# A change to a kernel

A Trainium2 kernel in raw Bass. Each change is traced through the code before it is run; then its result is given, and at the end why.

## The reference

~~~python
import numpy as np
import jax
import jax.numpy as jnp
def _softmax(x, axis=-1):
    return jax.nn.softmax(x, axis=axis)
def _gelu(x):
    return jax.nn.gelu(x, approximate=True)
def _silu(x):
    return jax.nn.silu(x)
def _sigmoid(x):
    return jax.nn.sigmoid(x)
def _layernorm(x, axis=-1, eps=1e-05):
    m = jnp.mean(x, axis=axis, keepdims=True)
    v = jnp.var(x, axis=axis, keepdims=True)
    return (x - m) / jnp.sqrt(v + eps)
def _scatter_add(tgt, idx, src, axis=0):
    return tgt.at[idx].add(src)
def _segment_sum(src, seg, n):
    return jax.ops.segment_sum(src, seg, n)
kernel_name = 'mk_recurrent_d1_jaxref_r8_e8dd9a'
def setup_inputs(seed: int=0):
    np.random.seed(seed)
    _w = jnp.asarray
    def _L0_attn_setup():
        import jax, jax.numpy as jnp
        import numpy as np
        N_EMBD = 128
        N_ATTN = 128
        N_HEAD = 16
        N_LAYER = 12
        LAYER_ID = 5
        CTX = 256
        BATCH = 8
        HEAD_SIZE = N_ATTN // N_HEAD
        K_CLAMP = 60.0
        K_EPS = 1e-16
        def _time_decay_init():
            first = 1
            f1 = 3.0 + (LAYER_ID - first) / (N_LAYER - 1 - first) * (1.2 - 3.0)
            f2 = 0.65 + (LAYER_ID - first) / (N_LAYER - 1 - first) * (0.4 - 0.65)
            if LAYER_ID == first:
                f1 += 0.5
            if LAYER_ID == N_LAYER - 2:
                f2 = 0.4
            if LAYER_ID == N_LAYER - 1:
                f2 = 0.37
            h = np.arange(N_HEAD, dtype=np.float64)
            decay_speed = np.power(f2, h / (N_HEAD - 1) * 7) * f1
            return np.log(decay_speed).astype(np.float32)[:, None]
        key = jax.random.key(seed)
        ks = jax.random.split(key, 5)
        x = jax.random.normal(ks[0], (BATCH, CTX, N_EMBD), dtype=jnp.float32)
        tm = np.ones((1, 1, N_EMBD), dtype=np.float32)
        tm[0, 0, :N_EMBD // 2] = 0.0
        scale = 0.02
        return {'x': x, 'time_decay': jnp.asarray(_time_decay_init()), 'time_first': jnp.full((N_HEAD, 1), np.log(0.3), dtype=jnp.float32), 'time_mix': jnp.asarray(tm), 'Wk': jax.random.normal(ks[1], (N_ATTN, N_EMBD), dtype=jnp.float32) * scale, 'Wv': jax.random.normal(ks[2], (N_ATTN, N_EMBD), dtype=jnp.float32) * scale, 'Wr': jax.random.normal(ks[3], (N_ATTN, N_EMBD), dtype=jnp.float32) * scale, 'Wo': jax.random.normal(ks[4], (N_EMBD, N_ATTN), dtype=jnp.float32) * scale}
    _L0_attn_in = _L0_attn_setup()
    def _L0_ffn_setup():
        import jax, jax.numpy as jnp
        import numpy as np
        B, T, D, H, E = (4, 256, 128, 512, 8)
        key = jax.random.key(seed)
        ks = jax.random.split(key, 7)
        x = jax.random.normal(ks[0], (B, T, D), dtype=jnp.float32)
        Wg = jax.random.normal(ks[1], (D, E), dtype=jnp.float32) / np.sqrt(D)
        bg = jax.random.normal(ks[2], (E,), dtype=jnp.float32) * 0.01
        W1 = jax.random.normal(ks[3], (E, D, H), dtype=jnp.float32) / np.sqrt(D)
        b1 = jax.random.normal(ks[4], (E, H), dtype=jnp.float32) * 0.01
        W2 = jax.random.normal(ks[5], (E, H, D), dtype=jnp.float32) / np.sqrt(H)
        b2 = jax.random.normal(ks[6], (E, D), dtype=jnp.float32) * 0.01
        return {'x': x, 'Wg': Wg, 'bg': bg, 'W1': W1, 'b1': b1, 'W2': W2, 'b2': b2}
    _L0_ffn_in = _L0_ffn_setup()
    _d = {'L0_attn_x': _L0_attn_in['x'], 'L0_attn_time_decay': _L0_attn_in['time_decay'], 'L0_attn_time_first': _L0_attn_in['time_first'], 'L0_attn_time_mix': _L0_attn_in['time_mix'], 'L0_attn_Wk': _L0_attn_in['Wk'], 'L0_attn_Wv': _L0_attn_in['Wv'], 'L0_attn_Wr': _L0_attn_in['Wr'], 'L0_attn_Wo': _L0_attn_in['Wo'], 'L0_ffn_Wg': _L0_ffn_in['Wg'], 'L0_ffn_bg': _L0_ffn_in['bg'], 'L0_ffn_W1': _L0_ffn_in['W1'], 'L0_ffn_b1': _L0_ffn_in['b1'], 'L0_ffn_W2': _L0_ffn_in['W2'], 'L0_ffn_b2': _L0_ffn_in['b2']}
    _x0 = _d['L0_attn_x']
    _d['L0_attn_x'] = jax.random.normal(jax.random.fold_in(jax.random.key(seed), 1), (2, 2048, 128), dtype=_x0.dtype)
    del _x0
    return _d
def reference(L0_attn_x, L0_attn_time_decay, L0_attn_time_first, L0_attn_time_mix, L0_attn_Wk, L0_attn_Wv, L0_attn_Wr, L0_attn_Wo, L0_ffn_Wg, L0_ffn_bg, L0_ffn_W1, L0_ffn_b1, L0_ffn_W2, L0_ffn_b2):
    def _L0_attn_ref(x, time_decay, time_first, time_mix, Wk, Wv, Wr, Wo):
        import jax, jax.numpy as jnp
        import numpy as np
        N_EMBD = 128
        N_ATTN = 128
        N_HEAD = 16
        N_LAYER = 12
        LAYER_ID = 5
        CTX = 256
        BATCH = 8
        HEAD_SIZE = N_ATTN // N_HEAD
        K_CLAMP = 60.0
        K_EPS = 1e-16
        def _time_decay_init():
            first = 1
            f1 = 3.0 + (LAYER_ID - first) / (N_LAYER - 1 - first) * (1.2 - 3.0)
            f2 = 0.65 + (LAYER_ID - first) / (N_LAYER - 1 - first) * (0.4 - 0.65)
            if LAYER_ID == first:
                f1 += 0.5
            if LAYER_ID == N_LAYER - 2:
                f2 = 0.4
            if LAYER_ID == N_LAYER - 1:
                f2 = 0.37
            h = np.arange(N_HEAD, dtype=np.float64)
            decay_speed = np.power(f2, h / (N_HEAD - 1) * 7) * f1
            return np.log(decay_speed).astype(np.float32)[:, None]
        B, T, C = x.shape
        H = time_decay.shape[0]
        D = Wk.shape[0] // H
        xs = jnp.pad(x, ((0, 0), (1, 0), (0, 0)))[:, :T]
        xm = x * time_mix + xs * (1.0 - time_mix)
        k = jnp.exp(jnp.minimum(xm @ Wk.T, K_CLAMP))
        v = xm @ Wv.T
        r = xm @ Wr.T
        kv = k * v
        lag = jnp.arange(T)[:, None] - jnp.arange(T)[None, :]
        dec = jnp.exp(time_decay[:, 0])[:, None, None]
        e = jnp.exp(-dec * jnp.maximum(lag - 1, 0).astype(jnp.float32))
        Wm = jnp.where(lag >= 1, e, 0.0)
        Wm = jnp.where(lag == 0, jnp.exp(time_first[:, 0])[:, None, None], Wm)
        kh = k.reshape(B, T, H, D)
        kvh = kv.reshape(B, T, H, D)
        wkv = jnp.einsum('htu,buhd->bthd', Wm, kvh).reshape(B, T, H * D)
        sum_k = jnp.einsum('htu,buhd->bthd', Wm, kh).reshape(B, T, H * D) + K_EPS
        rwkv = jax.nn.sigmoid(r) * wkv / sum_k
        return rwkv @ Wo.T
    def _L0_ffn_ref(x, Wg, bg, W1, b1, W2, b2):
        import jax, jax.numpy as jnp
        import numpy as np
        B, T, D, H, E = (4, 256, 128, 512, 8)
        gate_scores = x @ Wg + bg
        top1 = jnp.argmax(gate_scores, axis=-1)
        onehot = jax.nn.one_hot(top1, Wg.shape[-1], dtype=x.dtype)
        h = jax.nn.relu(jnp.einsum('btd,edh->beth', x, W1) + b1[None, :, None, :])
        y = jnp.einsum('beth,ehd->betd', h, W2) + b2[None, :, None, :]
        out = jnp.einsum('betd,bte->btd', y, onehot)
        return out
    x = L0_attn_x
    xn = _layernorm(x, axis=-1)
    s = _L0_attn_ref(xn, L0_attn_time_decay, L0_attn_time_first, L0_attn_time_mix, L0_attn_Wk, L0_attn_Wv, L0_attn_Wr, L0_attn_Wo)
    g = _silu(_L0_ffn_ref(xn, L0_ffn_Wg, L0_ffn_bg, L0_ffn_W1, L0_ffn_b1, L0_ffn_W2, L0_ffn_b2))
    x = x + s * g
    return x
_drawn_inputs = setup_inputs
def setup_inputs(seed=0):
    import zlib
    import numpy as np
    out = dict(_drawn_inputs(seed))
    spreads = {'L0_attn_time_first': (-1.2039728164672852, 0.6)}
    factors = {'L0_attn_time_decay': 8.0,
     'L0_attn_time_mix': 8.0,
     'L0_attn_Wk': 8.0,
     'L0_attn_Wv': 8.0,
     'L0_attn_Wr': 8.0,
     'L0_attn_Wo': 8.0,
     'L0_ffn_Wg': 8.0,
     'L0_ffn_bg': 8.0,
     'L0_ffn_W1': 8.0,
     'L0_ffn_b1': 44.604,
     'L0_ffn_W2': 8.0,
     'L0_ffn_b2': 200.0}
    for name, (base, spread) in spreads.items():
        noise = np.random.default_rng([zlib.crc32(name.encode()), seed]).standard_normal(out[name].shape)
        drawn = base * np.exp(spread * noise) if base else spread * noise
        out[name] = jnp.asarray(drawn.astype(out[name].dtype))
    for name, factor in factors.items():
        out[name] = (out[name] * factor).astype(out[name].dtype)
    return out
~~~

## The kernel

This version passes the check below. Parts that the changes do not touch are left out, as marked.

~~~python
from contextlib import ExitStack
import concourse.bass as bass
from concourse import mybir
F32 = mybir.dt.float32
BF16 = mybir.dt.bfloat16
F16 = mybir.dt.float16
I32 = mybir.dt.int32
ALU = mybir.AluOpType
ACT = mybir.ActivationFunctionType
AX = mybir.AxisListType
P = 128
BATCH, T = 2, 2048
TOK = BATCH * T
NT = TOK // P
BLK = 512
TPB = BLK // P
NB = TOK // BLK
NBB = NB // BATCH
HEADS = 16
HEAD = P // HEADS
E = 8
HID = 512
HC = HID // P
RING = 8
SLOTS = NT + E - 1
TURNS = -(-SLOTS // RING)
NS = TURNS * RING
PROJECT_AFTER = 6
PROJECT_EVERY = 4
SPARE = NS * P
XLOADS = 8
STAT = 6
LN_EPS = 1e-5
K_EPS = 1e-16
K_CLAMP = 60.0
WARM_UP = 46
TAYLOR = 9
SMALL_DECAY = 0.5
ROUND = 12582912.0
HALF_STEP = 127.0 / 256.0
BQ = E * HC
BK = 3 * BQ
class Steps:
    def __init__(self, eng, sem):
        self.eng, self.sem, self.n = eng, sem, 0
    def link(self, ins, meanwhile=None):
        ins.then_inc(self.sem, 1)
        self.n = self.n + 1
        if meanwhile:
            meanwhile()
        self.eng.wait_ge(self.sem, self.n)
def mixture_kernel(nc, x, time_decay, time_first, time_mix, Wk, Wv, Wr, Wo, Wg, bg, W1, b1, W2, b2, out):
    ctx = ExitStack()
    with ctx:
        def sb(name, shape, dt=F32):
            return ctx.enter_context(nc.sbuf_tensor(name, shape, dt))
        def bank(name):
            return ctx.enter_context(nc.psum_tensor(name, [P, BLK], F32))
        def sem(name):
            return ctx.enter_context(nc.semaphore(name))
        xn_rows = nc.dram_tensor("xn_rows", [TOK, P], F32).ap()
        g_rows = nc.dram_tensor("g_rows", [TOK + SPARE, P], F32).ap()
# ... lines 63 to 66 left out
        xmT = sb("xmT", [P, TOK])
        kef = xmT
        kT = sb("kT", [P, TOK])
        vT = sb("vT", [P, TOK])
        rT = sb("rT", [P, TOK])
        g_sb = kT[:, :].rearrange("p (n d) -> p n d", d=P)
# ... lines 73 to 75 left out
        wT = sb("wT", [P, 4, P])
# ... lines 77 to 80 left out
        bias_nat = sb("bias_nat", [BK, 2, P])
# ... lines 82 to 84 left out
        b1T = sb("b1T", [P, BQ])
# ... lines 86 to 101 left out
        ident = sb("ident", [P, P])
# ... lines 103 to 105 left out
        eps = sb("eps", [P, 1])
        sqrt_eps = sb("sqrt_eps", [P, 1])
# ... lines 108 to 154 left out
        gout = [sb(f"gout{j}", [P, P]) for j in range(RING)]
# ... lines 156 to 160 left out
        rw = [xnT_f[:, m * BLK:(m + 1) * BLK] for m in range(2)]
        ohlo_f = ohlo[:, :, :].rearrange("p n s -> p (n s)").bitcast(F32)
        den, rden, num, signum = (ohlo_f[:, m * BLK:(m + 1) * BLK] for m in range(4))
        psX, psH0, psH1, psT0, psT1, psY, psS, psG = [bank(f"ps{i}") for i in range(8)]
        psH, psT = [psH0, psH1], [psT0, psT1]
        psXg, psYe = [psX, psT0], [psY, psT1]
        psK = [psY, psH0, psH1]
# ... lines 168 to 176 left out
        ld_bias = sem("ld_bias")
# ... lines 178 to 182 left out
        dve_step = sem("dve_step")
# ... lines 184 to 198 left out
        xnT_ready = sem("xnT_ready")
# ... lines 200 to 212 left out
        idx_ready = sem("idx_ready")
        experts_ready = sem("experts_ready")
        kvr_ps = sem("kvr_ps")
        kvr_out = sem("kvr_out")
# ... lines 217 to 221 left out
        b1T_ps = sem("b1T_ps")
        b1T_ready = sem("b1T_ready")
        hid_ps = sem("hid_ps")
        hid_ready = sem("hid_ready")
        y_ps = sem("y_ps")
        g_ready = sem("g_ready")
        k_capped = sem("k_capped")
        kef_ready = sem("kef_ready")
        k_ready = sem("k_ready")
        rw_ready = sem("rw_ready")
        s_ps = sem("s_ps")
        s_ready = sem("s_ready")
        g_loaded = [sem(f"g_loaded{c}") for c in range(NB)]
        prod_ready = sem("prod_ready")
        out_dve = sem("out_dve")
        stored = sem("stored")
        NCONST = 14
        KVR = [(w, c) for b in range(BATCH) for w in range(3) for c in range(b * NBB, (b + 1) * NBB)]
        AFTER_KVR = {pair: m + 1 for m, pair in enumerate(KVR)}
        x_v = x.rearrange("b (n p) d -> p (b n) d", p=P)
        out_v = out.rearrange("b (n p) d -> p (b n) d", p=P)
        xn_v = xn_rows.rearrange("(n p) d -> p n d", p=P)
        g_v = g_rows[0:TOK, :].rearrange("(n p) d -> p n d", p=P)
        HALF = NT // 2
        block = ctx.enter_context(nc.Block())
        @block.sync
        def _(sp):
            for j in range(XLOADS):
                tiles = slice(j * NT // XLOADS, (j + 1) * NT // XLOADS)
                sp.dma_start(x_sb[:, tiles, :], x_v[:, tiles, :]).then_inc(ld_x[j], 16)
            for t, w in enumerate((Wk, Wv, Wr, Wo)):
                sp.dma_start(wnat[:, t, :], w).then_inc(ld_proj, 16)
            sp.wait_ge(bias_clear, 1)
            for j in range(TPB):
                sp.dma_start(bgp[j * 32:j * 32 + E, :], bg.rearrange("(e o) -> e o", o=1)).then_inc(ld_bg, 16)
            for j in range(3):
                sp.dma_start(bias_nat[j * BQ:(j + 1) * BQ, 0, :],
                             b1.rearrange("e (c h) -> (e c) h", h=P)).then_inc(ld_bias, 16)
                sp.dma_start(bias_nat[j * BQ:j * BQ + E, 1, :], b2).then_inc(ld_bias, 16)
            sp.wait_ge(ld_small, 16 * 2)
            sp.wait_ge(ld_proj, 16 * 4)
            sp.wait_ge(ld_bias, 16 * 6)
            sp.dma_start(w1[:, :, :], W1.rearrange("e d h -> d e h")).then_inc(ld_w1, 16)
            sp.dma_start(w2[:, :, :], W2.rearrange("e (c p) d -> p (e c) d", p=P)).then_inc(ld_w2, 16)
            for b in range(BATCH):
                sp.wait_ge(xn_pool, NBB * (b + 1))
                sp.wait_ge(xn_dve, NBB * (b + 1))
                sp.wait_ge(xn_act, NBB * (b + 1))
                sp.dma_start(xn_v[:, b * HALF:(b + 1) * HALF, :],
                             xn_sb[:, b * HALF:(b + 1) * HALF, :]).then_inc(xn_stored, 16)
            sp.wait_ge(experts_ready, 1)
            sp.wait_ge(ld_w1, 16)
            for n in range(SLOTS):
                e = sp.value_load(etab[0:1, n:n + 1], min_val=0, max_val=E - 1)
                if n >= 2:
                    sp.wait_ge(hid_ps, n - 1)
                sp.dma_start(w1e[n % 2][:, :], w1[:, bass.ds(e, 1), :].rearrange("p o h -> p (o h)")
                             ).then_inc(w1e_in[n % 2], 16)
            for j in range(RING):
                sp.wait_ge(scattered[j], 16 * len(range(j, SLOTS, RING)))
            sp.wait_ge(rw_ready, NB)
            for c in range(NB):
                tiles = slice(c * TPB, (c + 1) * TPB)
                sp.dma_start(g_sb[:, tiles, :], g_v[:, tiles, :]).then_inc(g_loaded[c], 16)
            for c in range(NB):
                sp.wait_ge(out_dve, c + 1)
                sp.dma_start(out_v[:, c * TPB:(c + 1) * TPB, :],
                             g_sb[:, c * TPB:(c + 1) * TPB, :]).then_inc(stored, 16)
            sp.wait_ge(stored, 16 * NB)
        @block.gpsimd
        def _(pool):
            g = nc.gpsimd
            step = Steps(pool, pool_step)
            g.memset(ones[:, :], 1.0).then_inc(ones_ready, 1)
            g.memset(eps[:, :], LN_EPS).then_inc(eps_ready, 1)
            step.link(g.memset(ident[:, :], 0.0))
            g.affine_select(out=ident[:, :], in_=ident[:, :], compare_op=ALU.not_equal, fill=1.0, base=0,
# ... lines 299 to 306 left out
            g.memset(bgp[:, :], 0.0)
            g.memset(bias_nat[:, 1, :], 0.0).then_inc(bias_clear, 1)
            step.link(g.memset(wgpad[:, :, :], 0.0))
            step.link(g.memset(before_q[:, :], 0.0))
# ... lines 311 to 313 left out
            step.link(g.memset(keep[:, :], 1.0))
            g.memset(keep[:, :].rearrange("p (b k) -> p b k", b=BATCH)[:, :, 0], 0.0).then_inc(consts, 1)
            step.link(g.memset(going[:, :, :], 1.0))
            g.memset(going[:, :, 0], 0.0).then_inc(consts, 1)
# ... lines 318 to 322 left out
            g.iota(first[:, :], pattern=[[-1, E]], base=E, channel_multiplier=0,
                   allow_small_or_imprecise_dtypes=True).then_inc(consts, 1)
            step.link(g.iota(iota_f[:, :], pattern=[[1, P]], base=0, channel_multiplier=0,
                             allow_small_or_imprecise_dtypes=True))
            g.tensor_scalar(iota_q[:, :], iota_f[:, :], -1.0 / P, None, ALU.mult).then_inc(consts, 1)
            g.iota(iota_s[:, :], pattern=[[1, NS]], base=0, channel_multiplier=0,
                   allow_small_or_imprecise_dtypes=True).then_inc(consts, 1)
            step.link(g.iota(tokc[:, :], pattern=[[P, NT]], base=-TOK // 2, channel_multiplier=1,
                             allow_small_or_imprecise_dtypes=True))
            g.tensor_scalar(tokc[:, NT // 2:], tokc[:, NT // 2:], 1.0, None, ALU.add).then_inc(consts, 1)
            g.iota(padrow[:, :], pattern=[[P, NS]], base=TOK // 2, channel_multiplier=1,
                   allow_small_or_imprecise_dtypes=True).then_inc(consts, 1)
            g.memset(z[:, :, :], 0.0).then_inc(consts, 1)
            pool.wait_ge(ld_small, 16 * 2)
            g.tensor_copy(wgpad[:, :, 0:E], wg[:, :].unsqueeze(1).to_broadcast([P, TPB, E])).then_inc(wg_ready, 1)
            pool.wait_ge(dec_ready, 1)
            step.link(g.tensor_scalar(ydec[:, :], dec[:, :], SMALL_DECAY, None, ALU.min))
# ... lines 340 to 369 left out
            def gather(s):
                j = s % RING
                if s >= RING:
                    pool.wait_ge(xgT_ps, s - RING + 1)
                g.indirect_dma_start(xg[j][:, :], None, xn_rows,
                                     bass.IndirectOffsetOnAxis(gidx[:, s:s + 1], 0)).then_inc(gathered[j], 16)
            def scatter(s):
                j = s % RING
                pool.wait_ge(g_ready, s + 1)
                g.indirect_dma_start(g_rows, bass.IndirectOffsetOnAxis(sidx[:, s:s + 1], 0), gout[j][:, :],
                                     None).then_inc(scattered[j], 16)
# ... lines 381 to 393 left out
        def _(dve):
# ... lines 395 to 397 left out
            def stats_tile():
                n = with_stats[0]
                with_stats[0] += 1
                if n % (NT // XLOADS) == 0:
                    dve.wait_ge(ld_x[n // (NT // XLOADS)], 16)
                return v.bn_stats(stats[:, n, :], x_sb[:, n, :])
# ... lines 404 to 427 left out
            def normalise_tile():
                n = own_tiles[normalised[0]]
                normalised[0] += 1
                v.tensor_scalar(xn_sb[:, n, :], x_sb[:, n, :], rstd[:, n:n + 1], nbias[:, n:n + 1],
                                ALU.mult, ALU.add).then_inc(xn_dve, 1)
            def normalise_first_half():
                if normalised[0] < len(own_tiles) // 2:
                    normalise_tile()
            def mix_shifted(k):
                dve.wait_ge(mixed_a, k + 1)
                b, c = divmod(k, NBB)
                if c:
                    dve.wait_ge(xnT_ready, k + 1)
                v.scalar_tensor_tensor(out=xmT[:, k * BLK:(k + 1) * BLK], in0=xnT[:, b, c * BLK:(c + 1) * BLK],
                                       scalar=omt[:, 0:1], in1=xmT[:, k * BLK:(k + 1) * BLK],
                                       op0=ALU.mult, op1=ALU.add).then_inc(xm_ready, 1)
            while with_stats[0] < HALF - TPB:
                stats_tile()
            dve.wait_ge(ld_small, 16 * 2)
            v.tensor_scalar(omt[:, :], tmix[:, :], -1.0, 1.0, ALU.mult, ALU.add).then_inc(omt_ready, 1)
            while with_stats[0] < HALF:
                last = stats_tile()
# ... lines 450 to 459 left out
            HN = NT // 2
            def pick_experts(h):
# ... lines 462 to 473 left out
                v.tensor_tensor_scan(cum[:, h, :, :].rearrange("p e n -> p (e n)"),
                                     going[:, :, :].rearrange("p e n -> p (e n)"),
                                     oh[:, h, :, :].rearrange("p e n -> p (e n)"), 0.0,
                                     ALU.mult, ALU.add).then_inc(oh_ready, 1)
            def place_rows(h):
                t = slice(h * HN, (h + 1) * HN)
                dve.wait_ge(rank_ps, h + 1)
                step.link(v.tensor_tensor(rsel[:, h, :, :],
                                          psR[:, h * E * HN:(h + 1) * E * HN].rearrange("p (e n) -> p e n", e=E),
                                          oh[:, h, :, :], ALU.mult))
                step.link(v.tensor_reduce(rank[:, t], rsel[:, h, :, :].rearrange("p e n -> p n e"), AX.X, ALU.add))
                step.link(v.tensor_scalar(hi_up[:, t], rank[:, t], -HALF_STEP, ROUND, ALU.add, ALU.add))
                step.link(v.scalar_tensor_tensor(out=lo_h[:, t], in0=hi_up[:, t], scalar=ROUND, in1=rank[:, t],
                                                 op0=ALU.subtract, op1=ALU.subtract))
            def rows_onehot(h):
                t = slice(h * HN, (h + 1) * HN)
                return v.tensor_tensor(ohlo[:, t, :], iota_q[:, :].unsqueeze(1).to_broadcast([P, HN, P]),
                                       lo_h[:, t].unsqueeze(2).to_broadcast([P, HN, P]), ALU.is_equal)
# ... lines 492 to 512 left out
                                      hi_h[:, :].unsqueeze(2).to_broadcast([P, NT, NS]), ALU.is_equal))
            v.tensor_tensor(ohhi[:, :, :], is_hi[:, :, :], tokc[:, :].unsqueeze(2).to_broadcast([P, NT, NS]), ALU.mult)
            rows_onehot(1).then_inc(onehots, 1)
            def cap_keys(b):
                here = slice(b * T, (b + 1) * T)
                dve.wait_ge(kvr_out, AFTER_KVR[0, (b + 1) * NBB - 1])
                v.tensor_scalar(kT[:, here], kT[:, here], K_CLAMP, None, ALU.min).then_inc(k_capped, 1)
            cap_keys(0)
            dve.wait_ge(inv_ps, 1)
            inv = psG[:, 0:NS]
            step.link(v.tensor_scalar(upper_half[:, :], inv, 0.0, None, ALU.is_gt))
            v.scalar_tensor_tensor(out=gidx[:, :], in0=inv, scalar=float(TOK // 2), in1=upper_half[:, :],
                                   op0=ALU.add, op1=ALU.subtract).then_inc(gidx_ready, 1)
            step.link(v.tensor_tensor(ecmp[:, :, :], iota_s[:, :].unsqueeze(2).to_broadcast([P, NS, E]),
                                      end_t[:, :].unsqueeze(1).to_broadcast([P, NS, E]), ALU.is_ge))
            step.link(v.tensor_reduce(esum[:, :], ecmp[:, :, :], AX.X, ALU.add))
            v.tensor_scalar(etab[:, :], esum[:, :], float(E - 1), None, ALU.min).then_inc(experts_ready, 1)
            v.tensor_scalar(pad_f[:, 0, :], inv, 0.0, None, ALU.is_equal)
            step.link(v.scalar_tensor_tensor(out=gidx_f[:, :], in0=inv, scalar=float(TOK // 2), in1=upper_half[:, :],
                                             op0=ALU.add, op1=ALU.subtract))
            mix_shifted(4)
            step.link(v.tensor_tensor(pad_f[:, 1, :], padrow[:, :], pad_f[:, 0, :], ALU.mult))
            mix_shifted(5)
            v.tensor_tensor(sidx[:, :], pad_f[:, 1, :], gidx_f[:, :], ALU.add).then_inc(idx_ready, 1)
            mix_shifted(6)
            mix_shifted(7)
            cap_keys(1)
            def attend(q):
                here = slice(q * BLK, (q + 1) * BLK)
                half_a, half_b = slice(0, BLK // 2), slice(BLK // 2, BLK)
                decay = a[:, 0:1].to_broadcast([P, BLK])
                n0 = step.n
                CARRY, KV, SCAN_K, SCAN_KV, DEN, NUM, RDEN_A, SIGNUM, RDEN_B = range(1, 10)
                v.tensor_scalar(z[:, :, 0:1], z[:, :, BLK:BLK + 1], keep[:, q:q + 1], None,
                                ALU.mult).then_inc(dve_step, 1)
                dve.wait_ge(kvr_out, AFTER_KVR[1, q])
                v.tensor_tensor(vT[:, here], kT[:, here], vT[:, here], ALU.mult).then_inc(dve_step, 1)
                dve.wait_ge(dve_step, n0 + CARRY)
                v.tensor_tensor_scan(zk[:, 1:BLK + 1], decay, kT[:, here], zk[:, 0:1],
                                     ALU.mult, ALU.add).then_inc(dve_step, 1)
                dve.wait_ge(dve_step, n0 + KV)
                v.tensor_tensor_scan(zkv[:, 1:BLK + 1], decay, vT[:, here], zkv[:, 0:1],
                                     ALU.mult, ALU.add).then_inc(dve_step, 1)
                dve.wait_ge(dve_step, n0 + SCAN_K)
                dve.wait_ge(kef_ready, q + 1)
                v.tensor_tensor(den[:, :], kef[:, here], zk[:, 0:BLK], ALU.add).then_inc(dve_step, 1)
                dve.wait_ge(dve_step, n0 + SCAN_KV)
                v.scalar_tensor_tensor(out=num[:, :], in0=vT[:, here], scalar=ef[:, 0:1],
                                       in1=zkv[:, 0:BLK], op0=ALU.mult, op1=ALU.add).then_inc(dve_step, 1)
                dve.wait_ge(dve_step, n0 + DEN)
                v.reciprocal(rden[:, half_a], den[:, half_a]).then_inc(dve_step, 1)
                dve.wait_ge(dve_step, n0 + NUM)
                dve.wait_ge(kvr_out, AFTER_KVR[2, q])
                v.tensor_tensor(signum[:, :], num[:, :], rT[:, here], ALU.mult).then_inc(dve_step, 1)
                v.reciprocal(rden[:, half_b], den[:, half_b]).then_inc(dve_step, 1)
                dve.wait_ge(dve_step, n0 + SIGNUM)
                if q >= 2:
                    dve.wait_ge(s_ps, q - 1)
                v.tensor_tensor(rw[q % 2][:, half_a], signum[:, half_a], rden[:, half_a], ALU.mult)
                dve.wait_ge(dve_step, n0 + RDEN_B)
                v.tensor_tensor(rw[q % 2][:, half_b], signum[:, half_b], rden[:, half_b],
                                ALU.mult).then_inc(rw_ready, 1)
                step.n = n0 + RDEN_B
            dve.wait_ge(decay_ready, 1)
            for q in range(NB):
                if q % NBB == 0:
                    dve.wait_ge(k_ready, q // NBB + 1)
                attend(q)
            dve.wait_ge(s_ready, NB)
            for c in range(NB + 1):
                if c < NB:
                    cols = slice(c * TPB, (c + 1) * TPB)
                    dve.wait_ge(g_loaded[c], 16)
                    v.tensor_tensor(g_sb[:, cols, :], g_sb[:, cols, :], s_sb[:, cols, :],
                                    ALU.mult).then_inc(prod_ready, 1)
                if c:
                    cols = slice((c - 1) * TPB, c * TPB)
                    dve.wait_ge(prod_ready, c)
                    v.tensor_tensor(g_sb[:, cols, :], g_sb[:, cols, :], x_sb[:, cols, :],
                                    ALU.add).then_inc(out_dve, 1)
        @block.scalar
        def _(act):
# ... lines 595 to 599 left out
            def deviation(h):
                t = slice(h * HALF, (h + 1) * HALF)
                act.wait_ge(var_ready, h + 1)
                s.activation(std[:, t], var[:, t], ACT.Sqrt, bias=eps[:, 0:1]).then_inc(std_ready, 1)
            act.wait_ge(ld_dec, 16 * 2)
            s.activation(dec[:, :], tdec[:, :], ACT.Exp).then_inc(act_step, 1)
            s.activation(ef[:, :], tfir[:, :], ACT.Exp).then_inc(act_step, 1)
            act.wait_ge(act_step, 1)
            s.activation(a_exp[:, :], dec[:, :], ACT.Exp, scale=-1.0).then_inc(dec_ready, 1)
            def normalise(k):
                n = k * TPB + 2
                act.wait_ge(ln_ready, k // NBB + 1)
                s.activation(xn_sb[:, n, :], x_sb[:, n, :], ACT.Identity, bias=nbias[:, n:n + 1],
                             scale=rstd[:, n:n + 1]).then_inc(xn_act, 1)
            def copy_xnT(k):
                b, c = divmod(k, NBB)
                act.wait_ge(xnT_ps, k + 1)
                s.copy(xnT[:, b, 1 + c * BLK:1 + (c + 1) * BLK], psT[k % 2][:, :]).then_inc(xnT_ready, 1)
            def mix_here(k):
                b, c = divmod(k, NBB)
                act.wait_ge(xnT_ready, k + 1)
                s.mul(xmT[:, k * BLK:(k + 1) * BLK], xnT[:, b, 1 + c * BLK:1 + (c + 1) * BLK],
                      tmix[:, 0:1]).then_inc(mixed_a, 1)
            def copy_logits(h):
                act.wait_ge(logits_ps, h + 1)
                s.activation(lgT[:, h, :], psL[h][:, :], ACT.Identity, bias=bgp[:, 0:1]).then_inc(lg_ready, 1)
# ... lines 626 to 638 left out
            for k in range(NBB, NB):
                normalise(k)
            act.wait_ge(ld_bg, 16 * TPB)
            copy_logits(0)
            copy_xnT(4)
            mix_here(2)
            copy_xnT(5)
            mix_here(3)
            copy_xnT(6)
            copy_xnT(7)
            act.wait_ge(wT_ps, 1)
            s.copy(wT[:, :, :].rearrange("p t d -> p (t d)"), psW[:, :]).then_inc(wT_ready, 1)
            copy_logits(1)
            def exp_keys(b):
                half = slice(b * T, (b + 1) * T)
                act.wait_ge(k_capped, b + 1)
                s.activation(kT[:, half], kT[:, half], ACT.Exp).then_inc(k_ready, 1)
            for m, (t, c) in enumerate(KVR):
                here = slice(c * BLK, (c + 1) * BLK)
                act.wait_ge(kvr_ps, m + 1)
                if t < 2:
                    s.copy((kT, vT)[t][:, here], psK[m % 3][:, :]).then_inc(kvr_out, 1)
                else:
                    s.activation(rT[:, here], psK[m % 3][:, :], ACT.Sigmoid).then_inc(kvr_out, 1)
                if m < NBB:
                    mix_here(NBB + m)
                if (t, c) == (2, NBB - 1):
                    exp_keys(0)
                if (t, c) == (1, NB - 1):
                    exp_keys(1)
            def scale_k(q):
                here = slice(q * BLK, (q + 1) * BLK)
                act.wait_ge(k_ready, q // NBB + 1)
                act.wait_ge(act_step, 2)
                s.activation(kef[:, here], kT[:, here], ACT.Copy, bias=K_EPS, scale=ef[:, 0:1]
                             ).then_inc(kef_ready, 1)
            def copy_xgT(n):
                act.wait_ge(xgT_ps, n + 1)
                s.copy(xgT[n % 2][:, :], psXg[n % 2][:, 0:P]).then_inc(layer1_in, 1)
            def relu(n):
                e = act.value_load(etab[0:1, n:n + 1], min_val=0, max_val=E - 1)
                act.wait_ge(hid_ps, n + 1)
                for c in range(HC):
                    cols = slice(c * P, (c + 1) * P)
                    last = s.activation(hidT[n % 2][:, cols], psH[n % 2][:, cols], ACT.Relu,
                                        bias=b1T[:, bass.ds(e * HC + c, 1)])
                last.then_inc(hid_ready, 1)
            def silu_y(n):
                act.wait_ge(y_ps, n + 1)
                if n >= RING:
                    act.wait_ge(scattered[n % RING], 16 * (n // RING))
                s.activation(gout[n % RING][:, :], psYe[n % 2][:, 0:P], ACT.Silu).then_inc(g_ready, 1)
            def copy_s(q):
                act.wait_ge(s_ps, q + 1)
                s.copy(s_sb[:, q * TPB:(q + 1) * TPB, :], psS[:, :].rearrange("p (n d) -> p n d", d=P)
                       ).then_inc(s_ready, 1)
            act.wait_ge(experts_ready, 1)
            act.wait_ge(b1T_ps, 1)
            s.copy(b1T[:, :], psT1[:, 0:BQ]).then_inc(b1T_ready, 1)
            act.wait_ge(b1T_ready, 1)
            act.wait_ge(kvr_ps, 3 * NB)
            scale_k(0)
            copy_xgT(0)
            act.wait_ge(inv_ps, 1)
            act.wait_ge(xn_stored, 16 * BATCH)
            for n in range(SLOTS):
                if n + 1 < SLOTS:
                    copy_xgT(n + 1)
                relu(n)
                if 0 < n < NB:
                    scale_k(n)
                q, r = divmod(n - PROJECT_AFTER, PROJECT_EVERY)
                if n >= PROJECT_AFTER and r == 1 and q < NB:
                    copy_s(q)
                if n:
                    silu_y(n - 1)
            silu_y(SLOTS - 1)
        @block.tensor
        def _(pe):
            t = nc.tensor
            pe.wait_ge(ones_ready, 1)
            for m in range(WARM_UP):
                t.matmul(psS[:, :], ones[:, :], ones[:, 0:1].to_broadcast([P, BLK]), start=True, stop=True)
            pe.wait_ge(consts, NCONST)
            def transposes(k):
                pe.wait_ge(xn_pool, k + 1)
                pe.wait_ge(xn_act, k + 1)
                pe.wait_ge(xn_dve, k + 1)
                if k >= 2:
                    pe.wait_ge(xnT_ready, k - 1)
                for j in range(TPB):
                    last = t.transpose(psT[k % 2][:, j * P:(j + 1) * P], xn_sb[:, k * TPB + j, :], ident[:, :])
                last.then_inc(xnT_ps, 1)
            def logits(k):
                h, j = divmod(k, NBB)
                if k == 0:
                    pe.wait_ge(wg_ready, 1)
                pe.wait_ge(xnT_ready, k + 1)
                last = t.matmul(psL[h][:, :], wgpad[:, :, :].rearrange("p j c -> p (j c)")[:, j * P:(j + 1) * P],
                                xnT[:, h, 1 + j * BLK:1 + (j + 1) * BLK], start=j == 0, stop=j == NBB - 1)
                if j == NBB - 1:
                    last.then_inc(logits_ps, 1)
            def logits_by_token(h):
                pe.wait_ge(lg_ready, h + 1)
                for i in range(TPB):
                    last = t.transpose(psB[h][:, i * P:(i + 1) * P], lgT[:, h, i * P:(i + 1) * P], ident[:, :])
                last.then_inc(gates, 1)
            def ranks(h):
                EN = E * NT // 2
                flat = lambda a: a[:, h, :, :].rearrange("p e n -> p (e n)")
                here = psR[:, h * EN:(h + 1) * EN]
                total = lambda b: cum[:, b, :, NT // 2 - 1]
                pe.wait_ge(oh_ready, h + 1)
                t.matmul(here, ones_q[:, :], flat(cum), start=True, stop=False)
                last = t.matmul(here, before_q[:, :], flat(oh), start=False, stop=h == 0)
                if h:
                    t.matmul(here, ones_q[:, :], total(0).unsqueeze(2).to_broadcast([P, E, NT // 2]),
                             start=False, stop=True)
                    t.matmul(psR[:, 2 * EN:2 * EN + E], ones_q[:, :], total(0), start=True, stop=False)
                    last = t.matmul(psR[:, 2 * EN:2 * EN + E], ones_q[:, :], total(1), start=False, stop=True)
                last.then_inc(rank_ps, 1)
            def kvr(m):
                w, c = KVR[m]
                if m >= 3:
                    pe.wait_ge(kvr_out, m - 2)
                pe.wait_ge(xm_ready, c + 1)
                last = t.matmul(psK[m % 3][:, :], wT[:, w, :], xmT[:, c * BLK:(c + 1) * BLK], start=True, stop=True)
                last.then_inc(kvr_ps, 1)
            transposes(0)
            transposes(1)
            logits(0)
            transposes(2)
            logits(1)
# ... lines 772 to 782 left out
            logits(6)
            pe.wait_ge(ld_proj, 16 * 4)
            for m in range(4):
                last = t.transpose(psW[:, m * P:(m + 1) * P], wnat[:, m, :], ident[:, :])
            last.then_inc(wT_ps, 1)
            logits(7)
            logits_by_token(1)
            pe.wait_ge(wT_ready, 1)
            for m in range(3):
                kvr(m)
            ranks(1)
            for m in range(3, 3 * NBB):
                kvr(m)
            pe.wait_ge(onehots, 1)
            for n in range(NT):
                last = t.matmul(psG[:, 0:NS], ohlo[:, n, :], ohhi[:, n, :], start=(n == 0), stop=(n == NT - 1))
            last.then_inc(inv_ps, 1)
            for m in range(3 * NBB, len(KVR)):
                kvr(m)
            def transpose_rows(n):
                pe.wait_ge(gathered[n % RING], 16 * (n // RING + 1))
                t.transpose(psXg[n % 2][:, 0:P], xg[n % RING][:, :], ident[:, :]).then_inc(xgT_ps, 1)
            def layer1(n):
                pe.wait_ge(layer1_in, n + 1)
                pe.wait_ge(w1e_in[n % 2], 16 * (n // 2 + 1))
                for c in range(HC):
                    cols = slice(c * P, (c + 1) * P)
                    last = t.matmul(psH[n % 2][:, cols], w1e[n % 2][:, cols], xgT[n % 2][:, :],
                                    start=True, stop=True)
                last.then_inc(hid_ps, 1)
            def layer2(n, e):
                if n >= 2:
                    pe.wait_ge(g_ready, n - 1)
                t.matmul(psYe[n % 2][:, 0:P], ones[0:BK, :],
                         pick2[:, bass.ds(e, 1), :].rearrange("p o d -> p (o d)"), start=True, stop=False)
                pe.wait_ge(hid_ready, n + 1)
                for c in range(HC):
                    cols = slice(c * P, (c + 1) * P)
                    last = t.matmul(psYe[n % 2][:, 0:P], hidT[n % 2][:, cols],
                                    w2[:, bass.ds(e * HC + c, 1), :].rearrange("p o d -> p (o d)"),
                                    start=False, stop=c == HC - 1)
                last.then_inc(y_ps, 1)
            def project(q):
                pe.wait_ge(rw_ready, q + 1)
                if q:
                    pe.wait_ge(s_ready, q)
                for j in range(TPB):
                    last = t.matmul(psS[:, j * P:(j + 1) * P], rw[q % 2][:, j * P:(j + 1) * P], wT[:, 3, :],
                                    start=True, stop=True)
                last.then_inc(s_ps, 1)
            def expert(n):
                return pe.value_load(etab[0:1, n:n + 1], min_val=0, max_val=E - 1)
            pe.wait_ge(experts_ready, 1)
            pe.wait_ge(bias_ready, 1)
            pe.wait_ge(same_row_ready, 1)
            pe.wait_ge(ld_w2, 16)
            pe.wait_ge(kvr_out, 3 * NB)
            pe.wait_ge(ld_bias, 16 * 6)
            t.transpose(psT1[:, 0:BQ], bias_nat[0:BQ, 0, :], ident[0:BQ, 0:BQ]).then_inc(b1T_ps, 1)
            transpose_rows(0)
            picked = expert(0)
            for n in range(SLOTS):
                if n + 1 < SLOTS:
                    transpose_rows(n + 1)
                layer1(n)
                if n:
                    layer2(n - 1, before)
                before = picked
                if n + 1 < SLOTS:
                    picked = expert(n + 1)
                q, r = divmod(n - PROJECT_AFTER, PROJECT_EVERY)
                if n >= PROJECT_AFTER and r == 0 and q < NB:
                    project(q)
            layer2(SLOTS - 1, before)
_INS = ['L0_attn_x', 'L0_attn_time_decay', 'L0_attn_time_first', 'L0_attn_time_mix', 'L0_attn_Wk', 'L0_attn_Wv',
        'L0_attn_Wr', 'L0_attn_Wo', 'L0_ffn_Wg', 'L0_ffn_bg', 'L0_ffn_W1', 'L0_ffn_b1', 'L0_ffn_W2', 'L0_ffn_b2']
def kernel(**inputs):
# ... lines 860 to 865 left out
    for name in _INS:
        arr = _np.ascontiguousarray(inputs[name])
        arrays[f"in_{name}"] = arr
        args.append(nc.dram_tensor(f"in_{name}", arr.shape, _mybir.dt.from_np(arr.dtype), kind="ExternalInput").ap())
    args.append(nc.dram_tensor("out_x", (BATCH, T, P), F32, kind="ExternalOutput").ap())
# ... lines 871 to 874 left out
~~~

## The check

Each version is built for the chip and then run in the instruction-level simulator with its race detector on. The run must end, and the outputs must be finite and agree with the reference within bounds. A version can fail by a data race, a semaphore race, a deadlock, NaN or inf, wrong values, a read of memory that it has not written, or a refusal by the build. The simulator fills memory that was never written with NaN and refuses most reads of bytes that still belong to an earlier tile.

## Change 1, to the kernel above

~~~diff
--- before.py
+++ after.py
@@ -1,3 +1,4 @@
+import math
 from contextlib import ExitStack
 import concourse.bass as bass
 from concourse import mybir
@@ -32,7 +33,8 @@
 STAT = 6
 LN_EPS = 1e-5
 K_EPS = 1e-16
-K_CLAMP = 60.0
+E_CLAMP = math.exp(60.0)
+EARLY = 3 * NBB
 WARM_UP = 46
 TAYLOR = 9
 SMALL_DECAY = 0.5
@@ -227,17 +229,19 @@
         g_ready = sem("g_ready")
         k_capped = sem("k_capped")
         kef_ready = sem("kef_ready")
-        k_ready = sem("k_ready")
         rw_ready = sem("rw_ready")
         s_ps = sem("s_ps")
         s_ready = sem("s_ready")
         g_loaded = [sem(f"g_loaded{c}") for c in range(NB)]
+        gated = sem("gated")
         prod_ready = sem("prod_ready")
         out_dve = sem("out_dve")
         stored = sem("stored")
         NCONST = 14
-        KVR = [(w, c) for b in range(BATCH) for w in range(3) for c in range(b * NBB, (b + 1) * NBB)]
+        KVR = ([(w, c) for w in range(3) for c in range(NBB)]
+               + [(w, c) for c in range(NBB, NB) for w in range(3)])
         AFTER_KVR = {pair: m + 1 for m, pair in enumerate(KVR)}
+        bank_of = lambda m: psK[m % 3] if m < EARLY else psG
         x_v = x.rearrange("b (n p) d -> p (b n) d", p=P)
         out_v = out.rearrange("b (n p) d -> p (b n) d", p=P)
         xn_v = xn_rows.rearrange("(n p) d -> p n d", p=P)
@@ -516,7 +520,7 @@
             def cap_keys(b):
                 here = slice(b * T, (b + 1) * T)
                 dve.wait_ge(kvr_out, AFTER_KVR[0, (b + 1) * NBB - 1])
-                v.tensor_scalar(kT[:, here], kT[:, here], K_CLAMP, None, ALU.min).then_inc(k_capped, 1)
+                v.tensor_scalar(kT[:, here], kT[:, here], E_CLAMP, None, ALU.min).then_inc(k_capped, 1)
             cap_keys(0)
             dve.wait_ge(inv_ps, 1)
             inv = psG[:, 0:NS]
@@ -536,7 +540,6 @@
             v.tensor_tensor(sidx[:, :], pad_f[:, 1, :], gidx_f[:, :], ALU.add).then_inc(idx_ready, 1)
             mix_shifted(6)
             mix_shifted(7)
-            cap_keys(1)
             def attend(q):
                 here = slice(q * BLK, (q + 1) * BLK)
                 half_a, half_b = slice(0, BLK // 2), slice(BLK // 2, BLK)
@@ -563,26 +566,30 @@
                 v.reciprocal(rden[:, half_a], den[:, half_a]).then_inc(dve_step, 1)
                 dve.wait_ge(dve_step, n0 + NUM)
                 dve.wait_ge(kvr_out, AFTER_KVR[2, q])
-                v.tensor_tensor(signum[:, :], num[:, :], rT[:, here], ALU.mult).then_inc(dve_step, 1)
+                v.scalar_tensor_tensor(out=signum[:, :], in0=rT[:, here], scalar=1.0, in1=num[:, :],
+                                       op0=ALU.add, op1=ALU.mult).then_inc(dve_step, 1)
                 v.reciprocal(rden[:, half_b], den[:, half_b]).then_inc(dve_step, 1)
                 dve.wait_ge(dve_step, n0 + SIGNUM)
                 if q >= 2:
                     dve.wait_ge(s_ps, q - 1)
-                v.tensor_tensor(rw[q % 2][:, half_a], signum[:, half_a], rden[:, half_a], ALU.mult)
+                v.scalar_tensor_tensor(out=rw[q % 2][:, half_a], in0=signum[:, half_a], scalar=0.5,
+                                       in1=rden[:, half_a], op0=ALU.mult, op1=ALU.mult)
                 dve.wait_ge(dve_step, n0 + RDEN_B)
-                v.tensor_tensor(rw[q % 2][:, half_b], signum[:, half_b], rden[:, half_b],
-                                ALU.mult).then_inc(rw_ready, 1)
+                v.scalar_tensor_tensor(out=rw[q % 2][:, half_b], in0=signum[:, half_b], scalar=0.5,
+                                       in1=rden[:, half_b], op0=ALU.mult, op1=ALU.mult).then_inc(rw_ready, 1)
                 step.n = n0 + RDEN_B
             dve.wait_ge(decay_ready, 1)
             for q in range(NB):
+                if q == 2:
+                    cap_keys(1)
                 if q % NBB == 0:
-                    dve.wait_ge(k_ready, q // NBB + 1)
+                    dve.wait_ge(k_capped, q // NBB + 1)
                 attend(q)
             dve.wait_ge(s_ready, NB)
             for c in range(NB + 1):
                 if c < NB:
                     cols = slice(c * TPB, (c + 1) * TPB)
-                    dve.wait_ge(g_loaded[c], 16)
+                    dve.wait_ge(gated, c + 1)
                     v.tensor_tensor(g_sb[:, cols, :], g_sb[:, cols, :], s_sb[:, cols, :],
                                     ALU.mult).then_inc(prod_ready, 1)
                 if c:
@@ -645,30 +652,16 @@
             copy_xnT(5)
             mix_here(3)
             copy_xnT(6)
+            s.activation(sqrt_eps[:, :], eps[:, :], ACT.Exp)
             copy_xnT(7)
             act.wait_ge(wT_ps, 1)
             s.copy(wT[:, :, :].rearrange("p t d -> p (t d)"), psW[:, :]).then_inc(wT_ready, 1)
             copy_logits(1)
-            def exp_keys(b):
-                half = slice(b * T, (b + 1) * T)
-                act.wait_ge(k_capped, b + 1)
-                s.activation(kT[:, half], kT[:, half], ACT.Exp).then_inc(k_ready, 1)
-            for m, (t, c) in enumerate(KVR):
-                here = slice(c * BLK, (c + 1) * BLK)
-                act.wait_ge(kvr_ps, m + 1)
-                if t < 2:
-                    s.copy((kT, vT)[t][:, here], psK[m % 3][:, :]).then_inc(kvr_out, 1)
-                else:
-                    s.activation(rT[:, here], psK[m % 3][:, :], ACT.Sigmoid).then_inc(kvr_out, 1)
-                if m < NBB:
-                    mix_here(NBB + m)
-                if (t, c) == (2, NBB - 1):
-                    exp_keys(0)
-                if (t, c) == (1, NB - 1):
-                    exp_keys(1)
+            act.wait_ge(b1T_ps, 1)
+            s.copy(b1T[:, :], psT1[:, 0:BQ]).then_inc(b1T_ready, 1)
             def scale_k(q):
                 here = slice(q * BLK, (q + 1) * BLK)
-                act.wait_ge(k_ready, q // NBB + 1)
+                act.wait_ge(k_capped, q // NBB + 1)
                 act.wait_ge(act_step, 2)
                 s.activation(kef[:, here], kT[:, here], ACT.Copy, bias=K_EPS, scale=ef[:, 0:1]
                              ).then_inc(kef_ready, 1)
@@ -683,36 +676,56 @@
                     last = s.activation(hidT[n % 2][:, cols], psH[n % 2][:, cols], ACT.Relu,
                                         bias=b1T[:, bass.ds(e * HC + c, 1)])
                 last.then_inc(hid_ready, 1)
-            def silu_y(n):
+            def copy_y(n):
                 act.wait_ge(y_ps, n + 1)
                 if n >= RING:
                     act.wait_ge(scattered[n % RING], 16 * (n // RING))
-                s.activation(gout[n % RING][:, :], psYe[n % 2][:, 0:P], ACT.Silu).then_inc(g_ready, 1)
+                s.copy(gout[n % RING][:, :], psYe[n % 2][:, 0:P]).then_inc(g_ready, 1)
             def copy_s(q):
                 act.wait_ge(s_ps, q + 1)
                 s.copy(s_sb[:, q * TPB:(q + 1) * TPB, :], psS[:, :].rearrange("p (n d) -> p n d", d=P)
                        ).then_inc(s_ready, 1)
+            def copy_kvr(m):
+                t, c = KVR[m]
+                here = slice(c * BLK, (c + 1) * BLK)
+                act.wait_ge(kvr_ps, m + 1)
+                ps = bank_of(m)
+                if t == 0:
+                    s.activation(kT[:, here], ps[:, :], ACT.Exp).then_inc(kvr_out, 1)
+                elif t == 1:
+                    s.copy(vT[:, here], ps[:, :]).then_inc(kvr_out, 1)
+                else:
+                    s.activation(rT[:, here], ps[:, :], ACT.Tanh, scale=0.5).then_inc(kvr_out, 1)
+            for m in range(EARLY):
+                copy_kvr(m)
+                if m < NBB:
+                    mix_here(NBB + m)
+            copy_xgT(0)
             act.wait_ge(experts_ready, 1)
-            act.wait_ge(b1T_ps, 1)
-            s.copy(b1T[:, :], psT1[:, 0:BQ]).then_inc(b1T_ready, 1)
             act.wait_ge(b1T_ready, 1)
-            act.wait_ge(kvr_ps, 3 * NB)
-            scale_k(0)
-            copy_xgT(0)
             act.wait_ge(inv_ps, 1)
             act.wait_ge(xn_stored, 16 * BATCH)
             for n in range(SLOTS):
                 if n + 1 < SLOTS:
                     copy_xgT(n + 1)
                 relu(n)
-                if 0 < n < NB:
+                if EARLY + n < len(KVR):
+                    copy_kvr(EARLY + n)
+                if n < NBB:
                     scale_k(n)
+                if len(KVR) - EARLY <= n < len(KVR) - EARLY + NBB:
+                    scale_k(NBB + n - len(KVR) + EARLY)
                 q, r = divmod(n - PROJECT_AFTER, PROJECT_EVERY)
                 if n >= PROJECT_AFTER and r == 1 and q < NB:
                     copy_s(q)
                 if n:
-                    silu_y(n - 1)
-            silu_y(SLOTS - 1)
+                    copy_y(n - 1)
+            copy_y(SLOTS - 1)
+            s.activation(sqrt_eps[:, :], eps[:, :], ACT.Silu)
+            for c in range(NB):
+                cols = slice(c * TPB, (c + 1) * TPB)
+                act.wait_ge(g_loaded[c], 16)
+                s.activation(g_sb[:, cols, :], g_sb[:, cols, :], ACT.Silu).then_inc(gated, 1)
         @block.tensor
         def _(pe):
             t = nc.tensor
@@ -759,10 +772,14 @@
                 last.then_inc(rank_ps, 1)
             def kvr(m):
                 w, c = KVR[m]
-                if m >= 3:
+                if m > EARLY:
+                    pe.wait_ge(kvr_out, m)
+                elif m == EARLY:
+                    pe.wait_ge(idx_ready, 1)
+                elif m >= 3:
                     pe.wait_ge(kvr_out, m - 2)
                 pe.wait_ge(xm_ready, c + 1)
-                last = t.matmul(psK[m % 3][:, :], wT[:, w, :], xmT[:, c * BLK:(c + 1) * BLK], start=True, stop=True)
+                last = t.matmul(bank_of(m)[:, :], wT[:, w, :], xmT[:, c * BLK:(c + 1) * BLK], start=True, stop=True)
                 last.then_inc(kvr_ps, 1)
             transposes(0)
             transposes(1)
@@ -787,18 +804,19 @@
             last.then_inc(wT_ps, 1)
             logits(7)
             logits_by_token(1)
+            pe.wait_ge(xnT_ready, NB)
+            pe.wait_ge(ld_bias, 16 * 6)
+            t.transpose(psT1[:, 0:BQ], bias_nat[0:BQ, 0, :], ident[0:BQ, 0:BQ]).then_inc(b1T_ps, 1)
             pe.wait_ge(wT_ready, 1)
             for m in range(3):
                 kvr(m)
             ranks(1)
-            for m in range(3, 3 * NBB):
+            for m in range(3, 2 * NBB):
                 kvr(m)
             pe.wait_ge(onehots, 1)
             for n in range(NT):
                 last = t.matmul(psG[:, 0:NS], ohlo[:, n, :], ohhi[:, n, :], start=(n == 0), stop=(n == NT - 1))
             last.then_inc(inv_ps, 1)
-            for m in range(3 * NBB, len(KVR)):
-                kvr(m)
             def transpose_rows(n):
                 pe.wait_ge(gathered[n % RING], 16 * (n // RING + 1))
                 t.transpose(psXg[n % 2][:, 0:P], xg[n % RING][:, :], ident[:, :]).then_inc(xgT_ps, 1)
@@ -832,19 +850,22 @@
                 last.then_inc(s_ps, 1)
             def expert(n):
                 return pe.value_load(etab[0:1, n:n + 1], min_val=0, max_val=E - 1)
+            for m in range(2 * NBB, EARLY):
+                kvr(m)
+            transpose_rows(0)
             pe.wait_ge(experts_ready, 1)
             pe.wait_ge(bias_ready, 1)
             pe.wait_ge(same_row_ready, 1)
             pe.wait_ge(ld_w2, 16)
-            pe.wait_ge(kvr_out, 3 * NB)
-            pe.wait_ge(ld_bias, 16 * 6)
-            t.transpose(psT1[:, 0:BQ], bias_nat[0:BQ, 0, :], ident[0:BQ, 0:BQ]).then_inc(b1T_ps, 1)
-            transpose_rows(0)
             picked = expert(0)
             for n in range(SLOTS):
                 if n + 1 < SLOTS:
                     transpose_rows(n + 1)
+                if n < 2:
+                    pe.wait_ge(kvr_out, EARLY - 1 + n)
                 layer1(n)
+                if EARLY + n < len(KVR):
+                    kvr(EARLY + n)
                 if n:
                     layer2(n - 1, before)
                 before = picked
~~~

### Trace

1. Hunks in order.
 - Constants: `K_CLAMP` becomes `E_CLAMP = math.exp(60.0)`, and `EARLY = 3 * NBB` = 12.
 - Semaphores: `k_ready` goes and `gated` comes. `KVR` is reordered and `bank_of` gives psK for m<12, otherwise psG.
 - DVE: the cap acts on exponentiated keys, `cap_keys(1)` moves to q==2, attend works on a tanh gate (+1, ×0.5), and the tail waits on `gated`.
 - ACT: dummy activations write `sqrt_eps`, the b1T copy moves up, `copy_kvr` fuses Exp/Tanh, `copy_y` replaces Silu, the scale_k schedule changes, and Silu runs on g_sb at the end.
 - PE: kvr waits change, the b1T transpose into psT1 moves up, kvr(8..11) follow the inverse matmul, transpose_rows(0) moves up, and kvr(12..23) go inside the slot loop.

2. Names and indices. NB=8, NBB=4, SLOTS=39, NS=40, BQ=32. NBB is defined before EARLY. The new KVR has m=0..11 as w-major over c 0..3, then m=12 (0,4), 13 (1,4), 14 (2,4), 15 (0,5), up to 21 (0,7), 22 (1,7), 23 (2,7). The `kvr_out` waits of `cap_keys` and `attend` go through `AFTER_KVR`: [0,3]=4, [0,7]=22, [1,4]=14, [2,4]=15, [2,7]=24. No printed line still uses `k_ready` or `K_CLAMP`.

3. PE on psK. For m=3..11, `pe.wait_ge(kvr_out, m - 2)` frees bank m%3. Does layer1(0) overwrite psH0 while m=10 is still being read? `pe.wait_ge(kvr_out, EARLY - 1 + n)` asks for 11, so copy_kvr(10) is done. For n=1 it asks for 12, covering m=11 in psH1. layer2(0) at n=1 writes psY, whose last kvr is m=9, needing 10; already met.

4. psG. The inverse fills psG[:, 0:40], and DVE reads it for upper_half, gidx, pad_f[0] and gidx_f. kvr(12) waits `idx_ready`, which the sidx instruction raises after the linked gidx_f; VectorE is a strict FIFO, so the earlier readers are behind it. kvr(13) waits kvr_out 13, raised by copy_kvr(12). Middle: kvr(18) waits 18. Last: kvr(23) waits 23. One bank, strictly alternating PE and ACT, so there is no bank collision.

5. psT1 for b1T. The xn transposes ended in psT1 with k=7; `pe.wait_ge(xnT_ready, NB)` covers ACT's read. The bias load is covered by ld_bias 96. The next psT1 writer is layer2(1) at n=2, whose bias matmul has no g_ready wait. It follows layer1(0), which waits layer1_in 1, and copy_xgT(0) follows the b1T copy on ACT. Whether psB, psL, psR or psW name psT1 lies in left-out lines. A psB[1] there could still be read by DVE in pick_experts(1), which is partly left out; nothing printed shows that alias. Open, but unsupported.

6. psX for transpose_rows(0), now before `experts_ready`. It waits gathered[0], and a useful gather needs gidx, which DVE issues after place_rows. If psX held ranks, they were read before gidx, so this closes as far as printed lines reach. transpose_rows(1) writes psT0, whose last reader is copy_xnT(6), already covered by xnT_ready 8.

7. kef is xmT. Does scale_k overwrite a block that a matmul still reads? Blocks 0..3 are written at n=0..3, after copy_kvr(11) waited kvr_ps 12; matmuls of c<4 are complete. Blocks 4..7 are written at n=12..15 (`NBB + n - 12`), after copy_kvr(23) at n=11 waited kvr_ps 24. The removed `kvr_ps, 3 * NB` wait is thus replaced by finer ones.

8. kT. cap_keys(0) waits kvr_out 4: Exp of c=0..3 written. cap_keys(1) waits 22, so all keys through c=7 are written. scale_k waits k_capped 1 or 2, and attend(0) and attend(4) wait k_capped 1 and 2. The kT space becomes g_sb when SP sees rw_ready 8, which follows kef_ready 8 and hence ACT's last read.

9. Deadlock: ACT and PE start. ACT waits b1T_ps; PE reaches it after lg_ready 2, which ACT raised just before. ACT copy_kvr(0..3) interleaves mix_here(4..7), giving DVE mixed_a 5..8. PE runs kvr(0..7), waits `onehots`, runs the inverse, then kvr(8..11); no printed DVE wait before onehots needs kvr_out above 4. copy_xgT(0) needs transpose_rows(0), which needs the gather of xn_rows, stored independently.

10. Deadlock: the slot loop. At n=0 PE does transpose 1, layer1(0), kvr(12); ACT does copy_xgT(1), relu(0), copy_kvr(12), scale_k(0). DVE's idx_ready needs mix_shifted(4) and (5), available early. At n=1 kvr(13) needs kvr_out 13 from ACT's n=0; layer2(0) then lets copy_y(0) go. At n=9 PE kvr(21) needs 21, from ACT n=8; ACT raises 22, and DVE passes cap_keys(1). Before that PE needs only rw_ready 1 at n=6, and attend(0) needs kef_ready 1 from n=0.

11. project(1) at n=10 needs rw_ready 2, and attend(1) precedes the cap. project(2) at n=14 needs attend(2): s_ps 1 and kef_ready 3 are met. ACT n=12 waits k_capped 2, given once DVE finishes attend(1) and sees 22. project(4) at n=22 needs attend(4) with kef_ready 5 from n=12 and s_ps 3 from n=14. project(7) is at n=34 and copy_s(7) at n=35, both below 39. No cycle appears.

12. The DVE step count in attend. cap_keys raises k_capped, not dve_step. The replaced instructions keep their increments: signum is still number 8, and the first rw half still has none. n0+9 remains right. The operands are SBUF float32 at partition 0, with immediate scalars.

13. Values. rT = tanh(r/2), signum = (rT+1)·num, and rw takes 0.5·signum·rden, which is sigmoid(r)·num/den. For very negative r the cancellation costs about 1e-7 absolute times a ratio of order v, which is small. min(exp(k), e^60) equals exp(min(k, 60)) unless exp overflows near 88.7. Entries of Wk have spread 0.16, and xm has 64 features of variance 1 and 64 of about 64+49=113; k has deviation about sqrt(7296·0.0256)=13.7. The limit is over six deviations; 524288 draws reach about five. Even allowing row-norm spread, inf is unlikely. e^60 times v stays far below 3e38.

14. Gate tail. copy_y scatters raw y, and all 39 scatters are awaited before g_sb loads. ACT waits g_loaded[c] 16, applies Silu in place, and raises gated c+1, which DVE awaits before its multiply. `act` ends its slot loop before this, and SP needs nothing from the tail until `out_dve`. Rows of g_rows beyond TOK are not loaded.

15. The dummy `sqrt_eps` writes read eps, which deviation() already used. Its first writer is in left-out lines. There is no printed reader, so only a same-engine overwrite remains, and ACT's waits between the writes, on `ln_ready` and `k_capped`, cover the earlier one.

16. Weighing: no fault follows from printed lines. The riskiest new access is kvr(12) writing the whole psG bank that DVE reads for the indices; `pe.wait_ge(idx_ready, 1)` closes it. Residual risks are an unseen alias of psT1 and an overflow of Exp. The forecast is a pass.

Verdict before the run: it passes the check (chance of passing: 87 in 100).

### Result

The version produced NaN or inf.

~~~text
NonfiniteError: dt.float32@ps5_set:[[512, 128], [1, 512]]_acted has 39 nonfinite elements, 0.05950927734375%
~~~

## Trying a fix

The message reports 39 of 65536 elements nonfinite in an activation output reading all 512 columns of `ps5`, which is `psY`, hence `psK[0]`. `copy_kvr(0)`, or `copy_kvr(3)`, now applies `ACT.Exp` to uncapped keys; float32 exp overflows above about 88.7. Step 13 treated keys as independent draws. Likely `split(key, 5)[1]` equals `fold_in(key, 1)`, so row i of `Wk` is 0.16 times token i's unnormalised x. The diagonal key is then near 8 * 0.16 * 64 = 82, and about a third of 128 exceed 88.7. The min in `cap_keys` comes too late for inf. A repair needs a finite exponential out of PSUM and the cap at 60: exponentiate half the key, cap at e^30, then square. This keeps the fused Exp. Other printed activations of keys have no such slip.

~~~diff
--- before.py
+++ after.py
@@ -34,5 +34,5 @@
 LN_EPS = 1e-5
 K_EPS = 1e-16
-E_CLAMP = math.exp(60.0)
+E_CLAMP = math.exp(30.0)
 EARLY = 3 * NBB
 WARM_UP = 46
@@ -521,5 +521,6 @@
                 here = slice(b * T, (b + 1) * T)
                 dve.wait_ge(kvr_out, AFTER_KVR[0, (b + 1) * NBB - 1])
-                v.tensor_scalar(kT[:, here], kT[:, here], E_CLAMP, None, ALU.min).then_inc(k_capped, 1)
+                step.link(v.tensor_scalar(kT[:, here], kT[:, here], E_CLAMP, None, ALU.min))
+                v.tensor_tensor(kT[:, here], kT[:, here], kT[:, here], ALU.mult).then_inc(k_capped, 1)
             cap_keys(0)
             dve.wait_ge(inv_ps, 1)
@@ -692,5 +693,5 @@
                 ps = bank_of(m)
                 if t == 0:
-                    s.activation(kT[:, here], ps[:, :], ACT.Exp).then_inc(kvr_out, 1)
+                    s.activation(kT[:, here], ps[:, :], ACT.Exp, scale=0.5).then_inc(kvr_out, 1)
                 elif t == 1:
                     s.copy(vT[:, here], ps[:, :]).then_inc(kvr_out, 1)
~~~

Half the key keeps Exp finite up to keys of about 177, far above the diagonal near 82. Squaring after the min gives exp(min(k, 60)), at most e^60. The link orders the square behind the min, and `attend` takes `n0` from the updated `step.n`, so its counts hold. Readers still wait for `k_capped`, now on the square. New risks are a doubled relative error of exp and a later fault hidden by the early stop; both seem small. Chance of passing: 85 in 100.

The patched version passed the check.

The pass confirms that halving the Exp input, with the cap at e^30 and the square, meets the check; it was not run on a chip. It cures the fault and keeps the fused Exp, at the price of one more VectorE instruction, and a linked wait before it, in `cap_keys`. The shared random stream was not tested. "comes too late for inf" holds for the check on the activation result; as arithmetic, `ALU.min` would bound +inf.

## Why change 1 failed

The deciding rule comes from the message: the check rejects a nonfinite activation result even if a later instruction would bound it. Before the change `copy_kvr` did not exist: `s.copy` moved raw keys to `kT`, `cap_keys` held them at 60, and `exp_keys` waited for `k_capped`.

On a chip the fault is probably harmless: whether Exp gives inf or a large saturated value, `ALU.min` with e^60 should leave the value the reference uses. That is likely rather than settled, and it was not run.

The trace in hindsight. Step 13 went wrong. It found the overflow at "near 88.7" and dismissed it because "The limit is over six deviations". The 13.7 is right only if keys are sums of independent terms, which was assumed. `setup_inputs` draws x and Wk from the same `jax.random.key(seed)`, so that independence had to be checked; the printed code does not give the JAX setting that decides it.

Even without that, the reference's `jnp.minimum(xm @ Wk.T, K_CLAMP)` stands before `exp`, and moving it after removes the only bound on the Exp input. The patched version does not move the clamp back: it halves the input and squares after the min.

Step 16 did list overflow as a residual risk, but its statement that no fault follows from printed lines, and its forecast of a pass, rested on step 13 and were wrong with it.

To carry over. When a clamp moves from before an exponential to after it, bound the exponential's input from the actual inputs, including arrays drawn from related random keys, because the check rejects an inf even if the next instruction caps it.
